# A change to a kernel

A Trainium2 kernel in raw Bass. Each change is traced through the code before it is run; then its result is given, and at the end why.

## The inputs

From the reference program:

~~~python
kernel_name = 'mk_flamingo_gated_d4_seqx_r4_8a89f1'
~~~

The reference program's inputs, by name, type and shape:

~~~text
x: float32 [8, 256, 256]
ctx_768: float32 [8, 256, 192]
mask_BxS_bk0: bool [8, 256]
g_xattn: float32 [4]
g_ffn: float32 [4]
L0_xattn_Wv: float32 [128, 256]
L0_xattn_bv: float32 [128]
L0_xattn_Wt: float32 [128, 192]
L0_xattn_bt: float32 [128]
L0_ffn_router_w: float32 [8, 256]
L0_ffn_router_b: float32 [8]
L0_ffn_w1: float32 [8, 256, 1024]
L0_ffn_b1: float32 [8, 1024]
L0_ffn_w2: float32 [8, 1024, 256]
L0_ffn_b2: float32 [8, 256]
L0_ffn_gamma: float32 [256]
L0_ffn_beta: float32 [256]
L1_xattn_Wq: float32 [256, 256]
L1_xattn_Wkv: float32 [512, 192]
L1_ffn_Wg: float32 [8, 256]
L1_ffn_W1: float32 [8, 682, 256]
L1_ffn_W2: float32 [8, 682, 256]
L1_ffn_W3: float32 [8, 256, 682]
L2_xattn_w_q: float32 [256, 1024]
L2_xattn_w_k: float32 [192, 1024]
L2_xattn_w_v: float32 [192, 1024]
L2_xattn_w_o: float32 [1024, 256]
L2_xattn_b_o: float32 [256]
L2_ffn_gate_w: float32 [8, 256]
L2_ffn_gate_bias: float32 [8]
L2_ffn_w1: float32 [8, 256, 256]
L2_ffn_w3: float32 [8, 256, 256]
L2_ffn_w2: float32 [8, 256, 256]
L2_ffn_sw1: float32 [512, 256]
L2_ffn_sw3: float32 [512, 256]
L2_ffn_sw2: float32 [256, 512]
L3_xattn_Wq: float32 [256, 256]
L3_xattn_bq: float32 [256]
L3_xattn_Wk: float32 [192, 256]
L3_xattn_bk: float32 [256]
L3_xattn_Wv: float32 [192, 256]
L3_xattn_bv: float32 [256]
L3_xattn_Wo: float32 [256, 256]
L3_xattn_bo: float32 [256]
L3_ffn_g_info: float32 [12, 2, 256]
L3_ffn_W_qkv: float32 [256, 768]
L3_ffn_W_proj: float32 [256, 256]
L3_ffn_b_proj: float32 [256]
~~~

## The kernel

This version passes the check below. Parts that the changes do not touch are left out, as marked.

~~~python
import math
from collections import defaultdict
from contextlib import ExitStack
import concourse.bass as bass
from concourse import mybir
F32 = mybir.dt.float32
U8 = mybir.dt.uint8
I32 = mybir.dt.int32
F32R = mybir.dt.float32r
ALU = mybir.AluOpType
ACT = mybir.ActivationFunctionType
AXX = mybir.AxisListType.X
RMAX = bass.bass_isa.ReduceOp.max
P = 128
B, S, D = 8, 256, 256
T = S // P
NT = B * T
DC = D // P
CTX, CK = 192, 96
NH = 16
# ... lines 21 to 26 left out
BLOCKS = 8 * XROWS // 512 + 8
F1T = -(-F1 // P)
F2 = 256
NE = 8
# ... lines 31 to 38 left out
class Wide:
# ... lines 40 to 42 left out
        self.heads, self.pairs, self.last = NH * B, NH * B // 4, NH * B + 8
        self.rooms, self.place, self.used = (5, 6, 7), {}, [0, 0, 0]
# ... lines 45 to 50 left out
    def jobs(self, i):
        u, r = i // 4 + self.AHEAD, i % 4
        jobs = [("kvq"[r], u)] if r < 3 and 0 <= u < self.pairs else []
# ... lines 54 to 62 left out
        self.banks, self.rooms = ((0, 1), (5, 6, 7)) if self.proj else ((0, 1, 5), (6, 7))
        self.top, self.vs = (50 if own else 48), 17
        self.packs = 16 * (10 if own else 6)
        self.base = defaultdict(int)
# ... lines 67 to 79 left out
        self.total = {"ct": 16 * B, "cs": 2 * B, "xs": B, "ws": 6, "qs": B, "ks": B, "xh": B, "kh": B, "qh": B, "st": NH * B,
                      "s": NH * B, "e": NH * B, "cl": NH * B, "oc": 2 * B, "pv": 4 * B, "ones": 16 * 6,
                      "mx": NH * B, "nh": 2 * B, "um": B, "ux": B}
# ... lines 83 to 101 left out
L3X = Packed("l3x", 0.25, bias=True, clip=True)
# ... lines 103 to 105 left out
class Mix:
    def __init__(self, name, f, ring, parts, slots, shared):
        self.name, self.f, self.ring, self.parts, self.slots, self.shared = name, f, ring, parts, slots, shared
        self.ft = -(-f // P)
        self.first = NBLK if shared else 0
        self.jobs = [tuple(range(shared))] * self.first + [(shared + k,) for k in range(NE + DYN)]
        self.sets = shared + NE + DYN
        self.tiles = [[(w, h) for w in job for h in range(self.ft)] for job in self.jobs]
# ... lines 114 to 127 stand in the diff
        for q in range(ring):
            for part in range(parts):
                self.total[f"w{q + ring * part}"] = 16 * len(range(q, self.sets, ring))
    def loaded(self, w, part):
        q = f"w{w % self.ring + self.ring * part}"
        return q, self.base[q] + 16 * (w // self.ring + 1)
# ... lines 134 to 136 left out
L1F = Mix("l1f", F1, 2, 2, 8, 0)
L2F = Mix("l2f", F2, 5, 1, 5, 2)
# ... lines 139 to 152 left out
class Chain:
    def __init__(self, eng, sem, base=0):
        self.eng, self.sem, self.base, self.k, self.total = eng, sem, base, 0, base
    def loop(self, i, per):
        self.total = self.base = self.total + self.k
        self.base = self.total + i * per
# ... lines 159 to 162 left out
        self.base, self.k = self.total, 0
    def link(self, ins):
        self.k += 1
        ins.then_inc(self.sem, 1)
        self.eng.wait_ge(self.sem, self.base + self.k)
def build(nc, a, out, layers=8):
    ctx = ExitStack()
    with ctx:
        def sb(name, shape, dt=F32):
            return ctx.enter_context(nc.sbuf_tensor(name, shape, dt))
# ... lines 173 to 190 left out
        w13 = under("w13", [P, n13])
# ... lines 192 to 229 left out
        ew = under("ew", [P, 2, EW])
        ewl = sb("ewl", [P, 2, EW], F32R)
# ... lines 232 to 239 stand in the diff
        def weights(e, s, w, part=None):
            flat = e[:, :, :].rearrange("p u w -> p (u w)")
            o, size, up = w % s.ring * expert_size(s.f), expert_size(s.f), expert_size(s.f) - s.ft * D
            return flat[:, slice(o, o + size) if s.parts == 1 else slice(o, o + up) if part == 0 else slice(o + up, o + size)]
        def expert(s, w):
            f = s.f
            full, part = f // P * P, DC * P if f % P else 0
            n, cuts = DC * full, []
            for e in (ewh, ewl):
                o = w % s.ring * expert_size(f)
                e = e[:, :, :].rearrange("p u w -> p (u w)")[:, o:o + expert_size(f)]
                cuts.append((e[:, 0:n].rearrange("p (c f) -> p c f", c=DC),
                             e[:, n:2 * n].rearrange("p (c f) -> p c f", c=DC),
                             e[:, 2 * n:2 * n + part].rearrange("p (c f) -> p c f", c=DC) if part else None,
                             e[:, 2 * n + part:expert_size(f)].rearrange("p (c f) -> p c f", c=-(-f // P))))
# ... lines 255 to 260 stand in the diff
        ct = sb("ct", [CK, 2, S])
        bst = sb("bst", [P, T, 6]); mv = sb("mv", [P, T, 2]); rstd = sb("rstd", [P, T])
        qT = arena[:, 0:8 * S].rearrange("p (g s) -> p g s", g=8)
        kT = arena[:, 8 * S:16 * S].rearrange("p (g s) -> p g s", g=8)
        on = [sb(f"on{t}", [P, D]) for t in range(T)]
        xt2 = arena[:, ARENA - DC * S:ARENA].rearrange("p (c s) -> p c s", c=DC)
# ... lines 267 to 273 left out
        rooms = {}
        for s in (L1F, L2F):
# ... lines 276 to 282 left out
            if s.shared:
                halves = [arena[:, n + 2048 + k * 512:n + 2560 + k * 512] for k in range(4)]
                seconds, r.all = arena[:, n + 1024:n + 2048], arena[:, n:n + NT * D]
            else:
                halves = [arena[:, n + 1024:n + 1536]] + [w13[:, k * 512:k * 512 + 512] for k in range(3)]
                seconds, r.all = w13[:, 1536:2560], arena[:, 0:NT * D]
# ... lines 289 to 295 stand in the diff
            n = math.prod(shape)
            return [split[:, o + k * n:o + (k + 1) * n] for k in range(3)]
        both_ = ewl[:, :, :].rearrange("p u w -> p (u w)")
        wq2, wk2 = (both_[0:r, 4 * inner * k:4 * inner * (k + 1)].rearrange("p (w c f) -> p w c f", w=2, c=2)
                    for k, r in ((0, P), (1, CK)))
        wv2 = split[0:CK, 8192:8192 + 4 * inner].rearrange("p (w c f) -> p w c f", w=2, c=2)
# ... lines 302 to 315 left out
        idle = sb("idle", [P, 3])
        pidle = sb("pidle", [P, 1])
        norms = sb("norms", [P, 2 * T])
        diag = arena[:, 7680:7680 + T * P].rearrange("p (t q) -> p t q", t=T)
        mhalf = sb("mhalf", [P, 2 * NH]); minus1 = sb("minus1", [P, T])
        strict = sb("strict", [P, P])
# ... lines 322 to 328 stand in the diff
        dyni = sb("dyni", [P, 2, NE], I32)
        ebase = sb("ebase", [P, 4, NE])
        more = sb("more", [P, 4, NE])
        lg = sb("lg", [P, NT, NE]); sel = sb("sel", [P, NT, NE]); gm = sb("gm", [P, NT])
# ... lines 333 to 336 left out
        kinds = sb("kinds", [P, 2, T, B, 2])
        zeros = sb("zeros", [P, 1, S]); umax = sb("umax", [P, 1])
# ... lines 339 to 350 stand in the diff
                   "xh", "kh", "qh", "um", "ux", "dve")
# ... lines 352 to 358 stand in the diff
        sm = group("sim", "q", "sq", "qc", "prod", "sums", "sqrt", "dve", "pool")
        table = nc.dram_tensor("rows_by_expert", (BLOCKS, 512, D), F32, kind="Internal").ap()
        block = ctx.enter_context(nc.Block())
        n_phase = {"l0x": 1, "l0f": 2, "l1x": 3, "l1f": 4, "l2x": 5, "l2f": 6, "l3x": 7, "sim": 8, "l3f": 9}
        order = [["l0x"], ["l0f"], ["l1x"], ["l1f"], ["l2x"], ["l2f"], ["l3x"], ["sim", "l3f"]]
        run = [n for l in order[:layers] for n in l]
        asked, requests = {}, 0
# ... lines 366 to 377 left out
        def _(sp):
            sp.dma_start(x[:, :, :], a["x"].rearrange("b (t p) d -> p (b t) d", p=P)).then_inc(g["x_in"], 16)
            for dst, src in ((w0v[:, :, :], a["w0v"]), (w0t[:, :, :], a["w0t"]), (b0v[:, :], a["b0v"]),
                             (b0t[:, :], a["b0t"]), (gates_x[:, :], a["g_xattn"].partition_broadcast(P)),
                             (gates_f[:, :], a["g_ffn"].partition_broadcast(P))):
                sp.dma_start(dst, src).then_inc(g["w0_in"], 16)
            def contexts(name, sem_in, sem_used, per):
                if n_phase[name] > 1:
                    sp.wait_ge(g["phase"], n_phase[name] - 1)
                sp.dma_start(ct[:, :, :], a["ctxT"][0, :, :, :]).then_inc(sem_in, 16)
                with sp.Fori(1, B) as n:
                    sp.wait_ge(sem_used, n * per)
                    sp.dma_start(ct[:, :, :], a["ctxT"][n, :, :, :]).then_inc(sem_in, 16)
            contexts("l0x", l0x["ct"], l0x["vt"], 1)
            def load_set(s, w, src):
                n = w - s.shared
                if n < 0:
                    src = src[NE + w, :, :]
                elif n < NE:
                    src = src[n, :, :]
                else:
                    e = sp.value_load(dyni[0:1, 0, n - NE:n - NE + 1], min_val=0, max_val=NE - 1)
                    src = src[bass.ds(e, 1), :, :].rearrange("o p w -> (o p) w")
                up = expert_size(s.f) - s.ft * D
                for part in range(s.parts):
                    cols = slice(0, expert_size(s.f)) if s.parts == 1 else (slice(0, up), slice(up, expert_size(s.f)))[part]
                    sp.dma_start(weights(ew, s, w, part), src[:, cols]).then_inc(mo[s.loaded(w, part)[0]], 16)
            def first_experts(s, src):
                if not s.shared:
                    sp.wait_ge(g["phase"], n_phase[s.name] - 1)
                else:
                    b, k = L2X.place["q", L2X.pairs - 1]
                    sp.wait_ge(wx[f"mp{b}"], k + 1)
                for w in range(s.ring):
                    load_set(s, w, src)
            def experts(s, src):
# ... lines 414 to 419 left out
                def rows_for(k):
                    e = k - s.first
                    if e == 0:
                        sp.wait_ge(m["sc"], at["sc"] + 16 * 2 * NT)
# ... lines 424 to 521 left out
        def _(pool):
# ... lines 523 to 533 left out
            pool.wait_ge(g["consts"], 11)
            done = [11]
            def select(t, fill, base, pattern, cm, op=ALU.not_equal):
                pool.wait_ge(g["consts"], done[0])
                nc.gpsimd.affine_select(out=t, in_=t, compare_op=op, fill=fill, base=base,
                                        pattern=pattern, channel_multiplier=cm).then_inc(g["consts"], 1)
# ... lines 540 to 549 left out
            pool.wait_ge(g["consts"], done[0])
            nc.gpsimd.memset(strict[:, :], 1.0).then_inc(g["consts"], 1)
            done[0] += 1
            select(strict[:, :], 0.0, 0, [[1, P]], -1, ALU.is_gt)
            pool.wait_ge(g["consts"], done[0])
            nc.gpsimd.memset(within[:, :, :], 1.0).then_inc(g["consts"], 1)
            pool.wait_ge(g["consts"], done[0] + 1)
            nc.gpsimd.memset(within[:, :, 0:1], 0.0).then_inc(g["consts"], 1)
            done[0] += 2
            for e in range(NE):
                for row, value in enumerate((e * XROWS, e * (XROWS // 512) + 1, e, NE * XROWS // 512 + e)):
                    nc.gpsimd.memset(ebase[:, row, e:e + 1], float(value)).then_inc(g["consts"], 1)
                    done[0] += 1
            g["n_consts"] = done[0]
            pool.dma_start(w01, a["w01"]).then_inc(g["w0f_in"], 16)
            pool.dma_start(w02, a["w02"]).then_inc(g["w0f_in"], 16)
# ... lines 566 to 570 left out
            later = [(raw1[:, 0, :, :], a["wq_l3x"]), (raw1[0:CK, 1, :, :], a["wk_l3x"]), (raw1[0:CK, 2, :, :], a["wv_l3x"])]
            later2 = [(raw2[0], a["wq_l2x"]), (raw2[1], a["wk_l2x"]), (raw2[2], a["wv_l2x"]), (wo["l2x"], a["wo_l2x"])]
# ... lines 573 to 578 left out
            for dst, src in loads:
                pool.dma_start(dst, src).then_inc(g["att_in"], 16)
            g["n_loads"] = len(loads)
            def root(m, k, out_, in_, power):
                pool.wait_ge(g["rq"], m["asked"] + k)
                nc.gpsimd.tensor_tensor(out_, in_, power, ALU.pow).then_inc(g["rd"], 1)
            def split_packed(s):
# ... lines 586 to 588 left out
                for dst, r, w in cuts:
                    nc.gpsimd.tensor_copy(dst[0:r, 0, :, :], raw[0:r, w, :, :]).then_inc(m["ws"], 1)
                pool.wait_ge(m["ws"], at["ws"] + 3)
                for dst, r, w in cuts:
                    nc.gpsimd.tensor_tensor(dst[0:r, 1, :, :], raw[0:r, w, :, :], dst[0:r, 0, :, :], ALU.subtract)\
                        .then_inc(m["ws"], 1)
            def packing(s):
                m, at = pk, s.base
                pool.wait_ge(g["phase"], n_phase[s.name] - 1)
                def used(what, n):
# ... lines 599 to 604 stand in the diff
                        pool.wait_ge(m["ct"], at["ct"] + 16 * p + 16)
                        if p > 0:
                            used("v", p - 1)
                        nc.gpsimd.tensor_copy(cT16[:, 0, :, :], ct[:, :, :]).then_inc(m["cs"], 1)
                        pool.wait_ge(m["cs"], at["cs"] + 2 * p + 1)
                        nc.gpsimd.tensor_tensor(cT16[:, 1, :, :], ct[:, :, :], cT16[:, 0, :, :], ALU.subtract)\
# ... lines 611 to 616 stand in the diff
                    for part in range(s.parts):
                        q, n = s.loaded(w, part)
                        k = w * s.parts + part
                        whole, low, high = (weights(t, s, w, part) for t in (ew, ewl, ewh))
                        pool.wait_ge(m[q], n)
                        nc.gpsimd.tensor_copy(high, whole).then_inc(m["wh"], 1)
                        pool.wait_ge(m["wh"], at["wh"] + k + 1)
                        nc.gpsimd.tensor_tensor(low, whole, high, ALU.subtract).then_inc(m["ws"], 1)
                all_rows = table.rearrange("b s d -> (b s) d")
                pool.wait_ge(g["phase"], n_phase[s.name] - 1)
# ... lines 627 to 631 left out
                pool.wait_ge(m["sl"], at["sl"] + 1)
                for t in range(NT):
                    for w in range(2):
# ... lines 635 to 661 stand in the diff
                    if n > 0:
                        b, k = s.place["v", 4 * n - 1]
                        pool.wait_ge(m[f"mp{b}"], k + 1)
                    pool.wait_ge(m["ct"], 16 * n + 16)
                    nc.gpsimd.tensor_copy(cT2[:, 0, :, :], ct[:, :, :]).then_inc(m["cs"], 1)
                    pool.wait_ge(m["cs"], 2 * n + 1)
                    nc.gpsimd.tensor_tensor(cT2[:, 1, :, :], ct[:, :, :], cT2[:, 0, :, :], ALU.subtract)\
                        .then_inc(m["cs"], 1)
                def normalise(i):
                    total = esum[:, i % NH, :]
                    pool.wait_ge(m["e"], i + 1)
                    nc.gpsimd.tensor_tensor(total, total, minus1[:, 0:T], ALU.pow).then_inc(m["psum"], 1)
                    pool.wait_ge(m["psum"], i + 1)
# ... lines 675 to 686 stand in the diff
                        normalise(i)
            for name in run:
                if name == "l0x":
                    root(l0x, 1, rstda[:, :], rstda[:, :], mhalf[:, 0:NT])
                    with pool.Fori(0, B) as n:
                        root(l0x, n + 2, norms[:, :], norms[:, :], mhalf[:, 0:2 * T])
# ... lines 693 to 711 left out
        def _(dve):
            V = nc.vector
            stt, ts, tt = V.scalar_tensor_tensor, V.tensor_scalar, V.tensor_tensor
            def root(m, k, ins):
                ins.then_inc(g["rq"], 1)
                dve.wait_ge(g["rd"], m["asked"] + k)
# ... lines 718 to 731 left out
            def all_stats(ch, m, first=B - 1):
# ... lines 733 to 739 left out
                root(m, 1, ts(rstda[:, :], mva[:, :, 1], LN_EPS, None, ALU.add))
            def normalise(n, b):
                for t in range(T):
                    r = bass.ds(n * T + t, 1)
                    ts(xnb(b, t), x[:, n * T + t, :], mva[:, r, 0], rstda[:, r],
# ... lines 745 to 750 stand in the diff
                V.memset(idle[:, 2:3], 0.0).then_inc(l0x["fin"], 1)
                normalise(0, 0)
                def finish(n, b):
# ... lines 754 to 758 left out
                    V.memset(idle[:, 1:2], 0.0).then_inc(l0x["fin"], 1)
# ... lines 760 to 774 left out
                V.memset(idle[:, 0:1], 0.0).then_inc(g["phase"], 1)
            def feed_forward():
# ... lines 777 to 779 left out
                def step(n, b, first, last):
# ... lines 781 to 788 left out
                    V.memset(idle[:, 1:2], 0.0).then_inc(l0f["yc"], 1)
# ... lines 790 to 796 left out
                V.memset(idle[:, 0:1], 0.0).then_inc(g["phase"], 1)
            def wide(s, gi):
# ... lines 799 to 804 left out
                def statistics(n):
# ... lines 806 to 811 left out
                    ts(rstd[:, :], mv[:, :, 1], LN_EPS, None, ALU.add).then_inc(g["rq"], 1)
                def normal(n):
                    dve.wait_ge(g["rd"], asked[s.name] + n + 1)
                    if n > 0:
                        made(("x", n - 1))
                    for t in range(T):
                        ts(xn[:, t, :], x[:, n * T + t, :], mv[:, t, 0:1], rstd[:, t:t + 1],
                           ALU.subtract, ALU.mult).then_inc(g["xn"], 1)
                def maximum(i):
                    dve.wait_ge(m["s"], i + 1)
                    V.tensor_reduce(nmax[:, i % NH, :], bank[i % 2][:, :].rearrange("p (t k) -> p t k", t=T),
                                    AXX, ALU.max, negate=True).then_inc(m["mx"], 1)
                def turned(j):
                    dve.wait_ge(m["pT"], j + 1)
                    if j >= 4:
                        dve.wait_ge(m["pv"], (j - 4) // 2 + 1)
                    V.tensor_copy(probT[j % 4], bank[2 + j % 2][:, :]).then_inc(m["pTc"], 1)
                def low_keys(u):
                    from_, done, _ = made(("k", u))
                    dve.wait_ge(m["kh"], u + 1)
                    if u >= 3:
                        dve.wait_ge(m["s"], 4 * (u - 2))
                    src = from_[:, :].rearrange("p (g s) -> p g s", g=2)
                    tt(keys2[u % 3][:, 1, :, :], src, keys2[u % 3][:, 0, :, :], ALU.subtract).then_inc(done, 1)
                def low_queries(u):
                    from_, done, _ = made(("q", u))
                    dve.wait_ge(m["qh"], u + 1)
                    if u >= 3:
                        dve.wait_ge(m["s"], 4 * (u - 2))
                    src = from_[:, :].rearrange("p (g s) -> p g s", g=2)
                    stt(queries2[u % 3][:, 1, :, :], src, s.qscale, queries2[u % 3][:, 0, :, :], ALU.mult, ALU.subtract)\
                        .then_inc(done, 1)
                def low_rows(n):
                    from_, done, _ = made(("x", n))
                    dve.wait_ge(m["xh"], n + 1)
# ... lines 847 to 850 left out
                def finish(n):
# ... lines 852 to 854 left out
                    tt(halves(sum_), halves(from_[:, :]),
                       bo[s.name][:, :].rearrange("p (o d) -> p o d", o=1).broadcast_to([P, T, D]), ALU.add).then_inc(done, 1)
# ... lines 857 to 862 stand in the diff
                    if 0 <= i < s.heads:
                        maximum(i)
                    if 0 <= i - s.LAG < s.heads:
                        turned(i - s.LAG)
                    for what, n in s.jobs(i - 1):
                        if what == "k":
                            low_keys(n)
                        if what == "q":
                            low_queries(n)
# ... lines 872 to 877 stand in the diff
                    if i % 16 == 7 and 0 <= i // 16 - 1:
                        finish(i // 16 - 1)
                    if i % 16 == 8 and 0 <= i // 16 - 1:
                        stats_of(i // 16 - 1)
                V.memset(idle[:, 0:1], 0.0).then_inc(g["phase"], 1)
            def packing(s, gi):
# ... lines 884 to 893 left out
                def statistics(n):
# ... lines 895 to 900 left out
                    ts(rstd[:, :], mv[:, :, 1], LN_EPS, None, ALU.add).then_inc(g["rq"], 1)
                def normal(n):
                    dve.wait_ge(g["rd"], asked[s.name] + n + 1)
# ... lines 904 to 907 left out
                    for t in range(T):
                        ts(xn[:, t, :], x[:, n * T + t, :], mv[:, t, 0:1], rstd[:, t:t + 1],
                           ALU.subtract, ALU.mult).then_inc(g["xn"], 1)
                def maximum(n, h):
# ... lines 912 to 914 left out
                    V.tensor_reduce(nmf[:, c, :, j, r], bank[s.banks[i % len(s.banks)]][:, :]
                                    .rearrange("p (t k) -> p t k", t=T), AXX, ALU.max, negate=True).then_inc(m["mx"], 1)
                def maxima(n, c):
                    dve.wait_ge(m["mx"], at["mx"] + n * NH + 8 * c + 8)
# ... lines 919 to 928 left out
                    tt(low, whole, high, ALU.subtract).then_inc(m["nh"], 1)
                def low_part(what, n, hl, bias=None):
# ... lines 931 to 943 left out
                    src = from_[:, :].rearrange("p (k s) -> p k s", k=2)
                    if what == "q" and s.own:
# ... lines 946 to 952 left out
                        tt(qx[:, 1, :, :], qxf[:, :, :], qx[:, 0, :, :], ALU.subtract).then_inc(m["ux"], 1)
                    high, low = hl[:, 0, :, :], hl[:, 1, :, :]
                    if bias is None:
                        tt(low, src, high, ALU.subtract).then_inc(m[parts], 1)
# ... lines 957 to 961 left out
                    V.memset(idle[:, 1:2], 0.0).then_inc(done, 1)
                def register_maxima(n):
# ... lines 964 to 967 left out
                    V.tensor_reduce(umax[0:NX, :], from_[0:NX, 0:S], AXX, ALU.max, negate=True).then_inc(m["um"], 1)
# ... lines 969 to 997 left out
                def finish(n):
# ... lines 999 to 1003 left out
                    ch.link(stt(x[:, n * T:(n + 1) * T, :], halves(both[:, :]), gate, x[:, n * T:(n + 1) * T, :],
                                ALU.mult, ALU.add))
                def clipped(i):
# ... lines 1007 to 1012 stand in the diff
                    for h in range(NH):
                        if s.clip and 0 <= n * NH + h - 1 < B * NH:
# ... lines 1015 to 1036 left out
                            outputs(n - 1, 1)
                        if h == 9 and n + 3 < B:
                            low_part("xT", n + 3, xT16)
# ... lines 1040 to 1045 stand in the diff
                        if h == 14 and n + 4 < B:
                            normal(n + 4)
                if s.proj:
# ... lines 1049 to 1052 left out
                V.memset(idle[:, 0:1], 0.0).then_inc(g["phase"], 1)
                return at["dve"] + ch.k
            def mixture(s, gi):
# ... lines 1056 to 1061 left out
                dve.wait_ge(m["lg"], at["lg"] + B)
# ... lines 1063 to 1067 left out
                V.memset(idle[:, 0:1], 0.0).then_inc(m["gd"], 1)
                if s.shared:
                    dve.wait_ge(m["ga"], at["ga"] + 1)
# ... lines 1071 to 1088 left out
                V.memset(idle[:, 0:1], 0.0).then_inc(m["mk"], 1)
                ch.link(tt(second[:, :, :], lg[:, :, :], larger[:, :, :], ALU.subtract))
                both = (larger, second)
                if not s.shared:
                    dve.wait_ge(m["ga"], at["ga"] + 1)
# ... lines 1094 to 1099 left out
                part = [scr[:, w * NT * NE:(w + 1) * NT * NE].rearrange("p (t e) -> p t e", e=NE) for w in range(3)]
                dve.wait_ge(m["rk"], at["rk"] + 1)
# ... lines 1102 to 1114 left out
                V.memset(idle[:, 0:1], 0.0).then_inc(m["sl"], 1)
# ... lines 1116 to 1133 left out
                ch.link(V.tensor_reduce(dynf[:, 0, :], p3[0], AXX, ALU.add))
                ch.link(V.tensor_reduce(dynf[:, 1, :], p3[2], AXX, ALU.add))
                ch.link(stt(value, dynf[:, 0, :], NE - 0.5, ebase[:, 3, :], ALU.is_gt, ALU.mult))
                ch.link(tt(dynf[:, 1, :], dynf[:, 1, :], value, ALU.add))
                ch.link(ts(dynf[:, 0, :], dynf[:, 0, :], NE - 1.0, None, ALU.min))
                ch.link(V.tensor_copy(dyni[:, :, :], dynf[:, :, :]))
# ... lines 1140 to 1146 stand in the diff
                        dve.wait_ge(m["xh"], at["xh"] + 2 * k + c + 1)
                        ins = tt(low[:, c, :], bank[6 + c][:, :], high[:, c, :], ALU.subtract)
                    ins.then_inc(m["xl"], 1)
                def hidden(k, i):
# ... lines 1151 to 1160 left out
                    tt(lo, whole, hi, ALU.subtract).then_inc(m["hid"], 1)
# ... lines 1162 to 1164 left out
                for k in range(len(s.jobs)):
# ... lines 1166 to 1171 left out
                    if k < s.first:
                        for i in range(2):
                            dve.wait_ge(m["y"], at["y"] + 2 * k + i + 1)
                            for j in range(2):
                                t = 4 * k + 2 * i + j
                                ins = stt(x[:, t, :], bank[4 + i][:, j * D:(j + 1) * D], tgf[:, gi:gi + 1], x[:, t, :],
# ... lines 1178 to 1192 stand in the diff
                V.memset(idle[:, 0:1], 0.0).then_inc(g["phase"], 1)
            def guide():
# ... lines 1195 to 1197 left out
                V.memset(idle[:, 2:3], 0.0).then_inc(sm["qc"], 1)
# ... lines 1199 to 1204 left out
                def step(n, b, first, last):
# ... lines 1206 to 1215 left out
                    V.tensor_reduce(ssq[:, heads], by_head(sq[b]), AXX, ALU.add).then_inc(sm["qc"], 1)
                steps(dve, step, ch, 1)
                dve.wait_ge(sm["qc"], B + 1)
                V.memset(idle[:, 0:1], 0.0).then_inc(sm["sums"], 1)
# ... lines 1220 to 1283 left out
        def _(act):
            A = nc.scalar.activation
            def copy(dst, src):
                return A(dst, src, ACT.Copy)
# ... lines 1288 to 1323 left out
                    copy(keys2[u % 3][:, 0, :, :], groups(from_)).then_inc(m["kh"], 1)
# ... lines 1325 to 1328 left out
                    A(queries2[u % 3][:, 0, :, :], groups(from_), ACT.Copy, scale=s.qscale).then_inc(m["qh"], 1)
# ... lines 1330 to 1352 left out
                    copy(oT2[:, u % 4 * 2:u % 4 * 2 + 2, :], groups(bank[4])).then_inc(m["oc"], 1)
# ... lines 1354 to 1367 left out
            def packing(s):
# ... lines 1369 to 1434 left out
                if s.own:
                    from_, done = made("masks", 0)
                    copy(masks[:, :, :], halves(from_[0:16, :])).then_inc(done, 1)
# ... lines 1438 to 1463 left out
            def mixture(s):
                m, r, at = mo, rooms[s.name], s.base
                for n in range(B):
                    if n >= 2:
                        act.wait_ge(m["lg"], at["lg"] + n - 1)
                    turned(s.name, n, n % 2)
                act.wait_ge(m["gd"], at["gd"] + 1)
                A(sel[:, :, :], sel[:, :, :], ACT.Exp).then_inc(m["ga"], 1)
                def high_part(k):
                    act.wait_ge(m["tp"], at["tp"] + k + 1)
                    for c in range(DC):
                        copy(r.xt[k % 2][0][:, c, :], bank[6 + c][:, :]).then_inc(m["xh"], 1)
# ... lines 1476 to 1482 left out
                def results(k):
                    e = k - s.first
                    for i in range(2):
                        act.wait_ge(m["y"], at["y"] + 2 * k + i + 1)
                        if e >= 2 and i == 0:
                            act.wait_ge(m[f"ys{e % 2}"], at[f"ys{e % 2}"] + 32 * (e // 2))
                        copy(r.y[(2 * e + i) % 4], bank[4 + i][:, :].rearrange("p (t d) -> p t d", d=D)).then_inc(m["yo"], 1)
# ... lines 1490 to 1492 left out
                for k in range(len(s.jobs)):
                    for i in range(1, len(s.tiles[k])):
                        silu(k, i)
                    if k + 2 < len(s.jobs):
                        high_part(k + 2)
                    if k + 1 < len(s.jobs):
                        silu(k + 1, 0)
# ... lines 1500 to 1511 stand in the diff
                    if not last:
                        turned("sim", n + 1, 1 - b)
# ... lines 1514 to 1520 left out
            act.wait_ge(g["w0_in"], 16 * 6)
            A(tgx[:, :], gates_x[:, :], ACT.Tanh).then_inc(g["tanh"], 1)
            A(tgf[:, :], gates_f[:, :], ACT.Tanh).then_inc(g["tanh"], 1)
            similarity()
            act.wait_ge(g["consts"], g["n_consts"])
            act.dma_start(table.rearrange("b s d -> (b s) d").rearrange("(p k) d -> p k d", p=P),
                          zeros[:, 0:1, :].broadcast_to([P, BLOCKS * 512 // P, D])).then_inc(g["zero"], 16)
            act.wait_ge(g["att_in"], 16 * g["n_loads"])
# ... lines 1529 to 1540 left out
        def _(pe):
# ... lines 1542 to 1554 left out
            def similarity():
# ... lines 1556 to 1561 left out
                def step(n, b, first, last):
# ... lines 1563 to 1567 left out
                    pe.wait_ge(l0x["ct"], n * 16 + 16)
# ... lines 1569 to 1610 left out
            def wide(s):
# ... lines 1612 to 1620 left out
                def keys(u):
                    pe.wait_ge(m["cs"], 2 * (u // 4) + 2)
# ... lines 1623 to 1638 left out
                def values_of(u):
                    pe.wait_ge(m["cs"], 2 * (u // 4) + 2)
# ... lines 1641 to 1650 left out
                        for c in range(DC):
                            ins = tr(to[:, c * S + t * P:c * S + (t + 1) * P], xn[:, t, c * P:(c + 1) * P], ident[:, :])
                    ins.then_inc(done, 1)
# ... lines 1654 to 1659 stand in the diff
                                 start=c == 0, stop=c == 7)
                    if t == T - 1:
# ... lines 1662 to 1675 left out
                def turn_probs(j):
                    pe.wait_ge(m["pn"], j + 1)
                    if j >= 2:
                        pe.wait_ge(m["pTc"], j - 1)
# ... lines 1680 to 1684 left out
                    ins.then_inc(m["pT"], 1)
                def values(gr):
                    pe.wait_ge(m["pTc"], 2 * gr + 2)
# ... lines 1688 to 1691 left out
                    if gr >= 2 and gr % 2 == 0:
                        pe.wait_ge(m["oc"], u)
                    for kt in range(T):
                        for j in range(2):
                            h = 2 * gr + j
                            ins = mm(bank[4][j * 64:j * 64 + 64, gr % 2 * S:gr % 2 * S + S],
                                     values2[u // 2 % 3][:, kt, h % 8 * 64:h % 8 * 64 + 64],
# ... lines 1699 to 1706 stand in the diff
                    if 0 <= i - s.LAG < s.heads:
                        turn_probs(i - s.LAG)
                    for what, n in s.jobs(i):
# ... lines 1710 to 1721 left out
            def packing(s):
# ... lines 1723 to 1736 left out
                def split_in(n):
                    if s.own:
                        pe.wait_ge(m["xs"], at["xs"] + n + 1)
                    else:
                        pe.wait_ge(m["cs"], at["cs"] + 2 * n + 2)
# ... lines 1742 to 1831 left out
                def outputs_turned(n):
# ... lines 1833 to 1837 left out
                    for c in range(DC):
                        part = to[:, c * P:(c + 1) * P]
# ... lines 1840 to 1935 left out
            def mixture(s, wg):
# ... lines 1937 to 1963 left out
                def turned(k):
                    if k < s.first:
                        src = r.all[:, 4 * k:4 * k + 4, :]
                    else:
                        q, n = s.rows_in(k)
                        pe.wait_ge(m[q], n)
                        src = r.rows[(k - s.first) % 2]
# ... lines 1971 to 1978 left out
                def up(k, i):
                    w, h = s.tiles[k][i]
                    n = s.a0[k] + i
                    w1, w2, ends, _ = zip(*expert(s, w))
# ... lines 1983 to 2053 left out
def kernel(**inputs):
# ... lines 2055 to 2079 left out
    shared = [(n["L2_ffn_sw1"][F2 * e:F2 * e + F2], n["L2_ffn_sw3"][F2 * e:F2 * e + F2],
# ... lines 2081 to 2116 left out
~~~

## The check

Each version is built for the chip and then run in the instruction-level simulator with its race detector on. The run must end, and the outputs must be finite and agree with the reference within bounds. A version can fail by a data race, a semaphore race, a deadlock, NaN or inf, wrong values, a read of memory that it has not written, or a refusal by the build. The simulator fills memory that was never written with NaN and refuses most reads of bytes that still belong to an earlier tile. The race detector takes semaphore waits and drains, with what follows from them, as order. Queue order serves between TensorE's matmuls and transposes, except in the row-tile case below; on another engine it does not order a compute instruction's write after an earlier compute instruction's read, whatever the distance. It also counts as data races, when nothing orders them, two engines on one PSUM bank and 32-partition quadrant, reads included; two matmuls from different row tiles of one tiling mode into one bank and quadrant; and two Pool instructions in which different Q7 cores both read or both write the same 16 partitions, the cores being counted from each operand's start partition. A wait on an engine's compute instruction covers its earlier compute instructions. Most reads of SBUF or PSUM bytes last written under another tensor's name are refused, padding included.

## Change 1, to the kernel above

~~~diff
--- before.py
+++ after.py
@@ -114,14 +114,14 @@
         self.a0 = [sum(len(t) for t in self.tiles[:k]) for k in range(len(self.jobs) + 1)]
         self.job_of = [k for k, t in enumerate(self.tiles) for _ in t]
         self.base = defaultdict(int)
-        self.total = {"lg": B, "gd": 1, "ga": 1, "rk": 1, "mk": 1, "sl": 1, "dy": 1, "sc": 16 * 2 * NT,
+        self.total = {"lg": B, "cb": B, "gd": 1, "ga": 1, "rk": 1, "mk": 1, "sl": 1, "dy": 1, "sc": 16 * 2 * NT,
                       "wh": parts * self.sets, "ws": parts * self.sets,
                       "tp": len(self.jobs), "xh": 2 * len(self.jobs), "xl": len(self.jobs), "y": 2 * len(self.jobs),
                       "yo": 2 * len(self.jobs)}
         for n in ("a", "sil", "prod", "hid"):
             self.total[n] = self.a0[-1]
-        for q in range(4):
-            self.total[f"gt{q}"] = 16 * 2 * NT // 4
+        for q in range(2):
+            self.total[f"gt{q}"] = 16 * 2 * NT // 2
         for q in range(2):
             self.total[f"xg{q}"] = 16 * len(range(q, NE + DYN, 2))
             self.total[f"ys{q}"] = 32 * len(range(q, NE + DYN, 2))
@@ -232,8 +232,6 @@
         w2 = under("w2", [P, 2, EW])
         ewh = sb("ewh", [P, 2, EW], F32R)
         inner = NH * 64
-        raw2 = [w2[0:r, u, o:o + 2 * inner].rearrange("p (c f) -> p c f", c=2)
-                for r, u, o in ((P, 0, 0), (CK, 0, 2 * inner), (CK, 1, 0))]
         wo["l2x"] = w2[:, 1, 2 * inner:4 * inner].rearrange("p (c f) -> p c f", c=8)
         w01 = ew[:, 0, 0:DC * F0 // 2 * 2].rearrange("p (c f) -> p c f", c=DC)
         w02 = ew[:, 1, 0:F0 // P * D].rearrange("p (c f) -> p c f", c=F0 // P)
@@ -255,6 +253,8 @@
             return cuts
         ARENA = 16384
         arena = under("arena", [P, ARENA])
+        raw2 = [t.rearrange("p (c f) -> p c f", c=2) for t in
+                (arena[:, 13824:13824 + 2 * inner], w2[0:CK, 1, 2 * inner:4 * inner], w2[0:CK, 1, 0:2 * inner])]
         split = sb("split", [P, ARENA], F32R)
         xn = sb("xn", [P, T, D])
         xt = sb("xt", [P, DC, S])
@@ -289,7 +289,7 @@
             r.rows = [t.rearrange("p (t d) -> p t d", d=D) for t in (arena[:, n:n + 1024], seconds)]
             r.all = r.all.rearrange("p (t d) -> p t d", d=D)
             r.y = [t.rearrange("p (t d) -> p t d", d=D) for t in halves]
-            r.back = arena[:, 0:2 * NT * D].rearrange("p (t d) -> p t d", d=D)
+            r.back = w13[:, 0:8 * D].rearrange("p (b t w d) -> p b t w d", b=2, t=T, w=2)
         scr = sb("scr", [P, NT * NE * NE])
         sil = [sb(f"sil{k}", [P, 512]) for k in range(2)]
         def threes(o, *shape):
@@ -322,7 +322,7 @@
         second = sb("second", [P, NT, NE])
         upto = sb("upto", [P, NE, NT])
         within = sb("within", [P, NE, NT])
-        gw = sb("gw", [P, 2, NT])
+        gw = {n: sb(f"gw_{n}", [P, 2, NT]) for n in ("l1f", "l2f")}
         slf = sb("slf", [P, 2, NT])
         sli = sb("sli", [P, 2, NT], I32)
         dynf = sb("dynf", [P, 2, NE])
@@ -339,12 +339,12 @@
         hm = sb("hm", [P, 2, NH]); bm = sb("bm", [P, NH]); rsel = sb("rsel", [P, NREG]); wcol = sb("wcol", [P, 1])
         def xnb(b, t):
             return xn[:, t, :] if b == 0 else on[t][:, :]
-        names = ("x_in", "w0_in", "w0f_in", "att_in", "consts", "tanh", "phase", "out_done", "w3_in", "w2a_in", "w2b_in",
+        names = ("x_in", "w0_in", "w0f_in", "att_in", "consts", "tanh", "phase", "out_done", "w3_in", "w2a_in", "w2b_in", "w2c_in",
                  "xn", "xnT", "xt", "rq", "rd", "zero", "masked")
         g = {n: sem(n) for n in names}
         def group(p, *ns):
             return {n: sem(f"{p}_{n}") for n in ns}
-        wx = group("l2x", "ct", "cs", "ws", "xh", "kh", "qh", "s", "mx", "e", "psum", "pn", "pT", "pTc", "pv", "oc", "dve",
+        wx = group("l2x", "ct", "cs", "wh", "wl", "xh", "kh", "qh", "s", "mx", "e", "psum", "pn", "pT", "pTc", "pv", "oc", "dve",
                    "mp0", "mp1", "mp2", "mf0", "mf1", "mf2")
         pk = group("pk", "ct", "cs", "xs", "ws", "qs", "ks", "st", "s", "e", "cl", "oc", "pv", "ones", "pl0", "pl1", "pl2", "kl0", "kl1", "kl2",
                    "nl00", "nl01", "nl10", "nl11", "mx", "nh", "mp0", "mp1", "mp2", "mf0", "mf1", "mf2",
@@ -352,7 +352,7 @@
         packs = {s.name: s for s in (L1X, L3X, L3F)}
         l0x = group("l0x", "fin", "ct", "vt", "vtc", "dots", "dg", "rows", "dve")
         l0f = group("l0f", "yc", "h", "hc", "y", "dve")
-        mo = group("mo", "lg", "gd", "ga", "rk", "mk", "sl", "dy", "sc", "gt0", "gt1", "gt2", "gt3",
+        mo = group("mo", "lg", "gd", "ga", "rk", "mk", "sl", "dy", "sc", "gt0", "gt1", "cb",
                    "w0", "w1", "w2", "w3", "w4", "wh", "ws", "xg0", "xg1", "ys0", "ys1", "tp", "xh", "xl",
                    "a", "sil", "prod", "hid", "y", "yo", "dve")
         L2F.base.update(L1F.total)
@@ -599,6 +599,8 @@
                     b, k = s.place[what, n]
                     pool.wait_ge(m[f"mp{b}"], at[f"mp{b}"] + k + 1)
                 root({"asked": asked[s.name]}, 1, rstd[:, :], rstd[:, :], mhalf[:, 0:T])
+                if s is L3X:
+                    gather(L2F, 2)
                 for n in range(-3, B):
                     p = n + 3
                     if p < B and not s.own:
@@ -611,6 +613,17 @@
                             .then_inc(m["cs"], 1)
                     if p + 1 < B:
                         root({"asked": asked[s.name]}, p + 2, rstd[:, :], rstd[:, :], mhalf[:, 0:T])
+                    if s is L3X and p + 3 < B:
+                        gather(L2F, p + 3)
+            def gather(s, n):
+                if n > 1:
+                    pool.wait_ge(mo["cb"], s.base["cb"] + n - 1)
+                for t in range(T):
+                    for w in range(2):
+                        nc.gpsimd.indirect_dma_start(
+                            rooms[s.name].back[:, n % 2, t, w, :], None, table.rearrange("b s d -> (b s) d"),
+                            bass.IndirectOffsetOnAxis(ap=sli[:, w, n * T + t:n * T + t + 1], axis=0))\
+                            .then_inc(mo[f"gt{n % 2}"], 16)
             def mixture(s):
                 m, r, at = mo, rooms[s.name], s.base
                 def split_set(w):
@@ -635,27 +648,25 @@
                         nc.gpsimd.indirect_dma_start(
                             all_rows, bass.IndirectOffsetOnAxis(ap=sli[:, w, t:t + 1], axis=0), r.all[:, t, :], None)\
                             .then_inc(m["sc"], 16)
+                if not s.shared:
+                    pool.dma_start(*later2[0]).then_inc(g["w2a_in"], 16)
+                else:
+                    for dst, src in later:
+                        pool.dma_start(dst, src).then_inc(g["w3_in"], 16)
                 for w in range(s.ring, s.sets):
                     split_set(w)
                 if not s.shared:
-                    for sem_, jobs, pairs in (("w2b_in", 14, later2[2:4]), ("w2a_in", 15, later2[0:2])):
-                        pool.wait_ge(m["y"], at["y"] + 2 * jobs)
-                        for dst, src in pairs:
-                            pool.dma_start(dst, src).then_inc(g[sem_], 16)
-                for q in range(2):
-                    pool.wait_ge(m[f"ys{q}"], at[f"ys{q}"] + s.total[f"ys{q}"])
-                for t in range(NT):
-                    for w in range(2):
-                        nc.gpsimd.indirect_dma_start(
-                            r.back[:, 2 * t + w, :], None, all_rows,
-                            bass.IndirectOffsetOnAxis(ap=sli[:, w, t:t + 1], axis=0)).then_inc(m[f"gt{t // 4}"], 16)
-                if not s.shared:
-                    for dst, src in later:
-                        pool.dma_start(dst, src).then_inc(g["w3_in"], 16)
+                    pool.wait_ge(m["y"], at["y"] + 2 * 14)
+                    for dst, src in later2[1:3]:
+                        pool.dma_start(dst, src).then_inc(g["w2b_in"], 16)
                 elif "l3x" in run:
                     pool.wait_ge(g["w3_in"], 16 * 3)
                     pool.wait_ge(m["y"], at["y"] + s.total["y"])
                     split_packed(L3X)
+                for q in range(2):
+                    pool.wait_ge(m[f"ys{q}"], at[f"ys{q}"] + s.total[f"ys{q}"])
+                gather(s, 0)
+                gather(s, 1)
             def wide(s):
                 m = wx
                 def context(n):
@@ -675,12 +686,17 @@
                     p3 = probs[i % 4].rearrange("p (t k) -> p t k", t=T)
                     nc.gpsimd.tensor_tensor(p3, p3, total.rearrange("p (t o) -> p t o", o=1).broadcast_to([P, T, S]),
                                             ALU.mult).then_inc(m["pn"], 1)
-                pool.wait_ge(m["ws"], 6)
+                pool.wait_ge(m["wl"], 3)
                 context(0)
                 root({"asked": asked[s.name]}, 1, rstd[:, :], rstd[:, :], mhalf[:, 0:T])
+                pool.dma_start(*later2[3]).then_inc(g["w2c_in"], 16)
+                gather(L1F, 2)
                 for i in range(s.FIRST, s.heads):
                     if i % 16 == 3 and 1 <= (i + 13) // 16 < B:
-                        root({"asked": asked[s.name]}, (i + 13) // 16 + 1, rstd[:, :], rstd[:, :], mhalf[:, 0:T])
+                        n = (i + 13) // 16
+                        root({"asked": asked[s.name]}, n + 1, rstd[:, :], rstd[:, :], mhalf[:, 0:T])
+                        if n + 2 < B:
+                            gather(L1F, n + 2)
                     if i % 16 == 6 and 1 <= (i + 10) // 16 < B:
                         context((i + 10) // 16)
                     if i >= 0:
@@ -745,6 +761,15 @@
                        ALU.subtract, ALU.mult).then_inc(g["xn"], 1)
             def add_to_x(n, t, branch, scalar):
                 return stt(x[:, n * T + t, :], branch, scalar, x[:, n * T + t, :], ALU.mult, ALU.add)
+            def combine(s, n, ch):
+                dve.wait_ge(mo[f"gt{n % 2}"], s.base[f"gt{n % 2}"] + 64 * (n // 2 + 1))
+                for w in range(2):
+                    for t in range(T):
+                        r = n * T + t
+                        ins = stt(x[:, r, :], rooms[s.name].back[:, n % 2, t, w, :], gw[s.name][:, w, r:r + 1], x[:, r, :],
+                                  ALU.mult, ALU.add)
+                    ch.link(ins)
+                V.memset(idle[:, 1:2], 0.0).then_inc(mo["cb"], 1)
             def similarity():
                 ch = Chain(dve, l0x["dve"])
                 all_stats(ch, l0x, 0)
@@ -857,6 +882,7 @@
                     dve.wait_ge(done, count)
                     ch.link(stt(x[:, n * T:(n + 1) * T, :], halves(sum_), tgx[:, gi:gi + 1], x[:, n * T:(n + 1) * T, :],
                                 ALU.mult, ALU.add))
+                combine(L1F, 0, ch)
                 statistics(0)
                 normal(0)
                 for i in range(s.FIRST, s.last):
@@ -872,6 +898,7 @@
                         if what == "x":
                             low_rows(n)
                     if i % 16 == 1 and 1 <= (i + 15) // 16 < B:
+                        combine(L1F, (i + 15) // 16, ch)
                         statistics((i + 15) // 16)
                     if i % 16 == 5 and 1 <= (i + 11) // 16 < B:
                         normal((i + 11) // 16)
@@ -1007,6 +1034,8 @@
                     dve.wait_ge(m["e"], at["e"] + i + 1)
                     ts(pT16[i % 8][:, :], pT16[i % 8][:, :], math.exp(FALL), math.exp(RAISE), ALU.max, ALU.min)\
                         .then_inc(m["cl"], 1)
+                if s is L3X:
+                    combine(L2F, 0, ch)
                 statistics(0)
                 normal(0)
                 for n in range(-3, B + 1):
@@ -1040,6 +1069,8 @@
                         if h == 10 and s.own and 0 <= n + 2 < B:
                             register_rows(n + 2)
                         if h == 11 and n + 4 < B:
+                            if s is L3X:
+                                combine(L2F, n + 4, ch)
                             statistics(n + 4)
                         if h == 13 and n + 3 < B:
                             low_part("k", n + 3, khl, bk3 if s.bias else None)
@@ -1140,7 +1171,7 @@
                 V.memset(idle[:, 0:1], 0.0).then_inc(m["dy"], 1)
                 for w in range(2):
                     ch.link(tt(part[w], sel[:, :, :], both[w][:, :, :], ALU.mult))
-                    ch.link(V.tensor_reduce(gw[:, w, :], part[w], AXX, ALU.add))
+                    ch.link(V.tensor_reduce(gw[s.name][:, w, :], part[w], AXX, ALU.add))
                 def low_part(k):
                     high, low = r.xt[k % 2]
                     for c in range(DC):
@@ -1178,15 +1209,12 @@
                                           ALU.mult, ALU.add)
                             ins.then_inc(m["yo"], 1)
                 if not s.shared and "l2x" in run:
-                    for k, w in enumerate((2, 0, 1)):
-                        dve.wait_ge(wx["ws"], 2 * k + 1)
+                    for k, w in enumerate((2, 1, 0)):
+                        dve.wait_ge(wx["wh"], k + 1)
                         dst = (wq2, wk2, wv2)[w]
-                        tt(dst[:, 1, :, :], raw2[w], dst[:, 0, :, :], ALU.subtract).then_inc(wx["ws"], 1)
-                for t in range(NT):
-                    if t % 4 == 0:
-                        dve.wait_ge(m[f"gt{t // 4}"], at[f"gt{t // 4}"] + 16 * 8)
-                    for w in range(2):
-                        ch.link(stt(x[:, t, :], r.back[:, 2 * t + w, :], gw[:, w, t:t + 1], x[:, t, :], ALU.mult, ALU.add))
+                        tt(dst[:, 1, :, :], raw2[w], dst[:, 0, :, :], ALU.subtract).then_inc(wx["wl"], 1)
+                for q in range(2):
+                    dve.wait_ge(m[f"ys{q}"], at[f"ys{q}"] + s.total[f"ys{q}"])
                 s.total["dve"] = ch.k
                 if not s.shared:
                     L2F.base["dve"] = at["dve"] + ch.k
@@ -1500,12 +1528,11 @@
                     if k >= s.first:
                         results(k)
                 if not s.shared and "l2x" in run:
-                    for w, loaded in ((2, "w2b_in"), (0, "w2a_in"), (1, "w2a_in")):
-                        act.wait_ge(g[loaded], 16 * 2)
-                        if w != 2:
-                            act.wait_ge(wx["ws"], 2 if w == 0 else 4)
+                    act.wait_ge(g["w2a_in"], 16)
+                    act.wait_ge(g["w2b_in"], 16 * 2)
+                    for w in (2, 1, 0):
                         dst = (wq2, wk2, wv2)[w]
-                        copy(dst[:, 0, :, :], raw2[w]).then_inc(wx["ws"], 1)
+                        copy(dst[:, 0, :, :], raw2[w]).then_inc(wx["wh"], 1)
             def guide():
                 turned("sim", 0)
                 def step(n, b, first, last):
@@ -1654,6 +1681,7 @@
                 def projected(n, t):
                     to, done = room(("y", n))
                     if t == 0:
+                        pe.wait_ge(g["w2c_in"], 16)
                         pe.wait_ge(m["oc"], 4 * n + 4)
                     for c in range(8):
                         ins = mm(to[:, t * D:(t + 1) * D], oT2[:, c, t * P:(t + 1) * P], wo[s.name][:, c, :],
@@ -1699,8 +1727,7 @@
                                      probT[h % 4][:, kt * S:(kt + 1) * S], start=kt == 0, stop=kt == T - 1)
                     ins.then_inc(m["pv"], 1)
                 pe.wait_ge(g["phase"], n_phase[s.name] - 1)
-                pe.wait_ge(m["ws"], 6)
-                pe.wait_ge(g["w2b_in"], 16 * 2)
+                pe.wait_ge(m["wl"], 3)
                 for i in range(s.FIRST, s.last):
                     if 0 <= i < s.heads:
                         scores(i)
~~~

### Trace

1. The hunks, in order.
- `Mix.total` gains `cb`; gather semaphores go from four of 128 to two of 256.
- `raw2` moves: wq to arena 13824:15872, wk to `w2[0:CK,1,2048:4096]`; wv stays in `w2[0:CK,1,0:2048]`.
- `r.back` moves from arena 0:8192 to `w13[:,0:2048]`, two buffers of 1024.
- `gw` becomes two tensors. `w2c_in` is new, and `wx["ws"]` becomes `wh` and `wl`.
- Pool gets `gather`, called for n = 0, 1 in the mixture and for 2..7 in `wide` or L3X `packing`. The `later` and `later2` loads move, and `split_packed(L3X)` now precedes two gathers.
- DVE gets `combine` per n. The final add in `mixture` becomes waits on `ys`.
- ACT copies the weights in order 2, 1, 0.
- PE waits on `w2c_in` and `wl`.

2. Do the `gt` counts agree? `for q in range(2)` totals 16·2·16//2 = 256. One `gather` issues T·2 = 4 DMAs of 16, so 64. n = 0, 2, 4, 6 give 256 on `gt0`. `combine` waits `base + 64 * (n // 2 + 1)`: 64 at n=0, 128 at n=2, 256 at n=6. Could n and n+2 be in flight together? `gather` at n waits `cb` at base + n−1, so combines 0..n−2 are complete, and each had waited out its own 64. Only one gather per semaphore is in flight. L2F's base comes from `L2F.base.update(L1F.total)`, so it starts at 256 for `gt` and 8 for `cb`. The counts hold.

3. Is there a cycle in `wide`? DVE runs `combine(L1F, 0)` and then `statistics(0)`. Pool's root 1 waits for that, then `gather(L1F, 2)` needs `cb` ≥ 1. At i=1 DVE runs combine 1, whose gather was issued in the mixture. At i=3 Pool runs root 2, then gather 3 with `cb` ≥ 2. At i=17 DVE needs gather 2, already issued. At i=83 n=6 and n+2=8 is not below B, so gather 7 was the last, issued at i=67 for combine 7 at i=97. No cycle appears.

4. And in L3X? Pool at n=−3 has p=0: root 2, then gather 3 with `cb` base + 2. DVE reaches combine 1 at n=−3, h=11, before `statistics(1)`. At p=4, gather 7 needs combine 5, reached at DVE n=1, h=11; combine 7 comes at n=3. Root p+2 has already waited for `statistics(p + 1)`, so each `cb` wait is met.

5. Are x and `gw` safe after their late use? `combine` links every pair of adds, so x rows n are complete before `statistics(n)` reads them. Within one w the two t rows are disjoint; the link waits on the later instruction and covers the earlier. `gw_l1f` is read in `wide`, and L2F writes `gw_l2f`. `sli` and `table` are rewritten by L2F only after the `wide` phase, when combine 7 has consumed its gather. These stay ordered.

6. The weights of l2x. Pool loads wk and wv after `y` ≥ 28 into slot 1, columns 0:4096, the columns where wv and wo went after that same wait. ACT waits `w2a_in` 16 and `w2b_in` 32, then copies 2, 1, 0; DVE waits `wh` k+1 and subtracts. wo overwrites wk's bytes: Pool waits `wl` ≥ 3, which covers the DVE reads and, through `wh`, the ACT reads. PE waits `w2c_in` before reading wo. That overwrite closes. For wq in arena 13824:15872 the mixture's printed L1F use includes 0:4096; offset n of the row buffers is set in left-out lines. The visible PE waits in `wide` cover `wl` ≥ 3.

7. Is `w13` free for L1F's buffers? `r.y` uses w13 0:1536 and `rows[1]` uses 1536:2560. Gathers 0 and 1 follow the waits on both `ys` totals, so the y stores have landed and the earlier transposes are done. Closed for L1F.

8. Is `w13` free at the end of L2F? L2F's y and rows lie in arena, so they do not collide. The staged L3X weights are another matter. `later` fills `raw1`, defined in left-out lines. The printed structure points to `w13`: L2F alone keeps y and `seconds` out of it while `raw1` was already loaded. In the old order the load came after the `ys` waits that free w13's y buffers. The change now delays it until `wide` has finished with `back` in w13. The exact columns are not printed.

9. With `raw1` there, the Pool order at L2F's end is `split_packed(L3X)`, two waits on `ys{q}`, `gather(s, 0)` and `gather(s, 1)`. The last three instructions of the split read `raw[0:r, w, :, :]` by `tensor_tensor(..., ALU.subtract)` and only do `.then_inc(m["ws"], 1)`. The function's sole wait on `ws` is at `at["ws"] + 3`, before them, so it covers the copies and not the subtractions. The full 6 is not awaited by Pool there.

10. Does another wait order it? `ys` is raised by stores of y, not by Pool's subtractions. `gather` waits `cb` only for n > 1, so gathers 0 and 1 have no wait of their own. The DMAs of gathers 0 and 1 together write w13 0:2048. By the Trainium skill's page on the GPSIMD engine, consecutive Pool instructions are no barrier between Q7 cores, and completion gates only what waits on the semaphore. The check also says queue order on an engine other than TensorE does not put a compute instruction's write after an earlier compute instruction's read, and it takes waits and drains as order. Thus the DMA write and subtraction reads are unordered if their columns meet. The old version had no such write: `back` was in arena.

11. Does the `later` load itself race with earlier w13 use? It follows L2F's phase wait, after DVE finished L1F combine 7. It is ordered, and `w3_in` ≥ 48 precedes the split.

12. Weighing: counters, cycles and weight staging hold on the printed lines. The exposed place is gather 0 or 1 of L2F overwriting `w13` behind the split's unawaited reads. It depends on the left-out address of `raw1`, which the code's arrangement makes likely. The forecast is a data race there; if `raw1` lies elsewhere, a pass is the expected result.

Verdict before the run: it fails with a data race (chance of passing: 42 in 100).

### Result

The version failed with a data race.

~~~text
RaceCondition: Single-core race (core 0)
WRITE(w13) without proper synchronization with prior op READ(w13) which is Pool instruction #620, but this WRITE is only synchronized with Pool instructions through #619. The current op is SDMA packets on SWDGE queue 0 (qPoolDynamic) engines 0,1,2,3,4,5,6,7,8,9,10,11,12,13,14,15 (#129 on engine 0).
Prior Instruction I-2840 :  PL TensorTensor wait:S[pk_ws]>=9 out=[dt.float32r@wqs16_set+512:[[1024, 128], [1, 512]]] in=[dt.float32@w13_set:[[2560, 128], [1, 512]], dt.float32r@wqs16_set:[[1024, 128], [1, 512]]] op=AluOpType.subtract  update:S[pk_ws]++1
Current Instruction I-2847 :  PL DMACopy out=[dt.float32@w13_set:[[2560, 128], [1, 256]]] in=[dt.float32@rows_by_expert_set:[[256, 20480], [1, 256]], dt.int32@sli_set:[[32, 128], [1, 1]], R[Pool_last_index_2845]] queue=qPoolDynamic mode=Copy oob_is_err=True cce_op=AluOpType.bypass single_packet=False ant_dge_precooked=False  update:S[mo_gt0]+=16
~~~

## Trying a fix

Steps 9 and 10 found it: #620 is the split's first subtraction, reading w13 0:512. Its wait pk_ws>=9 covers only the three copies, through #619, and I-2847 overwrites w13 0:256. The repair must await 12, base 6 plus 6, before the gather. Inside split_packed, every caller is covered.

~~~diff
--- before.py
+++ after.py
@@ -593,4 +593,5 @@
                     nc.gpsimd.tensor_tensor(dst[0:r, 1, :, :], raw[0:r, w, :, :], dst[0:r, 0, :, :], ALU.subtract)\
                         .then_inc(m["ws"], 1)
+                pool.wait_ge(m["ws"], at["ws"] + 6)
             def packing(s):
                 m, at = pk, s.base
~~~

All six increments of `ws` come from Pool instructions issued before the new wait, and the total per phase is 6, so the wait can neither deadlock nor pass early. Gathers 0 and 1 then follow every raw read of w13. The first fault may have hidden another in L3X: gathers 2 to 7 keep writing w13 there, and left-out lines may use those bytes. That risk is moderate; a pass is more likely. Chance of passing: 73 in 100.

The patched version passed the check.

The pass confirms that awaiting the sixth increment orders gathers 0 and 1 after the split's reads of `w13`; the patched version was not run on a chip. The feared further collision in L3X did not appear. The patch cures the fault and keeps the change whole. Inside `split_packed` the wait also holds Pool at any other call, though no other is printed.

## Why change 1 failed

The check's rule decides it: outside TensorE, queue order does not put a write after an earlier compute instruction's read, so a DMA issued by Pool needs a wait or an explicit drain that covers the reading instruction. The Trainium skill's page "GPSIMD Engine Reference" agrees that completion holds back only what waits on the semaphore. Before the change, `back` lay in the arena and its gathers were issued before the split.

The trace in hindsight. The forecast of a data race was right, and steps 9 and 10 decided it. Step 8 was a guess from layout, since `raw1` is defined in left-out lines; the message bears it out with a read that starts at the first column of `w13`. Step 6 left the arena placement of wq open for the same kind of reason. The patched version keeps that placement, and the check raised nothing there.

To carry over. When a DMA writes memory that earlier compute reads, on the engine that issues the DMA or on another, check that some wait or an explicit drain before the DMA covers the last reader on each such engine, directly or through what follows from it.
